# A change to a kernel

A Trainium2 kernel in raw Bass. Each change is traced through the code before it is run; then its result is given, and at the end why.

## The kernel

This version passes the check below. Parts that the changes do not touch are left out, as marked.

~~~python
from contextlib import ExitStack
import numpy as np
import concourse.bass as bass
from concourse import mybir
F32 = mybir.dt.float32
F32R = mybir.dt.float32r
I32 = mybir.dt.int32
ALU = mybir.AluOpType
ACT = mybir.ActivationFunctionType
P = 128
FEATURES = 26
VECTORS = FEATURES + 1
DIM = 128
BATCH = 2048
TILES = BATCH // P
TILES_PER_UNIT = 2
UNITS = TILES // TILES_PER_UNIT
UNIT = TILES_PER_UNIT * P
ONE_HOT = [1, 10, 13, 14, 15, 22, 0]
GATHERED = [f for f in range(FEATURES) if f not in ONE_HOT]
ONE_HOT_TABLES = len(ONE_HOT)
ORDER = [0] + [f + 1 for f in GATHERED] + [f + 1 for f in ONE_HOT]
TRANSPOSED = 1 + len(GATHERED)
PER_BANK = 4
BANKFULS = TRANSPOSED // PER_BANK
SLOT = 32
SAMPLES_PER_GROUP = P // SLOT
GROUPS = P // SAMPLES_PER_GROUP
UNIT_GROUPS = TILES_PER_UNIT * GROUPS
BATCH_GROUPS = 8
BATCHES = GROUPS // BATCH_GROUPS
ROW_STEP = VECTORS + 1
PAIR_J = VECTORS - 1
PAIR_K = (VECTORS - 1) // 2
PAIRS = VECTORS * (VECTORS - 1) // 2
PAIR_CHUNKS = 3
PAIR_ROWS = PAIRS // PAIR_CHUNKS
J_PER_CHUNK = PAIR_ROWS // PAIR_K
HIDDEN1 = 512
HIDDEN2 = 256
H1_CHUNKS = HIDDEN1 // P
H2_CHUNKS = HIDDEN2 // P
ONE_HOT_RING = 16
PREFILL = 8
BEFORE_SCORES = 10
def chunking(rows):
    chunks = -(-rows // P)
    while rows % chunks:
        chunks += 1
    return chunks, rows // chunks
def pair_rows():
    rows = []
    for c in range(PAIR_CHUNKS):
        js = range(c * J_PER_CHUNK, min((c + 1) * J_PER_CHUNK, PAIR_J))
        flat = [ROW_STEP * j + k for j in js for k in range(1, PAIR_K + 1)]
        rows += flat
    rows += [ROW_STEP * j + PAIR_K + 1 for j in range(PAIRS - PAIR_J * PAIR_K)]
    return [(x // VECTORS, x % VECTORS) for x in rows]
def top1_row_order():
    place = {}
    for n in range(VECTORS):
        for m in range(n + 1, VECTORS):
            place[n, m] = DIM + len(place)
    pairs = []
    for n, m in pair_rows():
        a, b = sorted((ORDER[n], ORDER[m]))
        pairs.append(place[a, b])
    return list(range(DIM)) + list(range(DIM + PAIRS, 2 * DIM + PAIRS)) + pairs
def dlrm_tower(nc, dense, ids, one_hot_ids, tables, w1, w2, mlp_columns, out):
    chunks_of, rows_of = zip(*(chunking(tables[f].shape[0]) for f in ONE_HOT))
    total_chunks = sum(chunks_of)
    first_chunk = [sum(chunks_of[:k]) for k in range(ONE_HOT_TABLES)]
    max_chunks = max(chunks_of)
    chunk_kinds = sorted(set(chunks_of))
    early = range(ONE_HOT_TABLES // 2 + 1)
    late = range(len(early), ONE_HOT_TABLES)
    dense_v = dense.rearrange("(p t) d -> p t d", t=TILES)
    ids_v = ids.rearrange("(p t) f -> p (t f)", t=TILES)
    out_v = out.rearrange("(p t) x -> p (t x)", t=TILES)
    w1_pairs = w1[2 * DIM :, :].rearrange("(c r) o -> r c o", r=PAIR_ROWS)
    products = nc.dram_tensor("products_scratch", [VECTORS * VECTORS, UNIT], F32).ap()
# ... lines 82 to 85 left out
    with ctx:
        def sb(name, shape, dt=F32):
            return ctx.enter_context(nc.sbuf_tensor(name, shape, dt))
        def pb(name, shape, dt=F32):
            return ctx.enter_context(nc.psum_tensor(name, shape, dt))
        def sem(name):
            return ctx.enter_context(nc.semaphore(name))
# ... lines 93 to 96 left out
        E = sb("E", [P, 2, TILES_PER_UNIT, P * SLOT])
        staging = E[:, 1, :, :].rearrange("p j x -> p (j x)").rearrange("p (c d) -> p c d", d=DIM)
        table_hi = sb("table_hi", [P, total_chunks, DIM], F32R)
        table_lo = sb("table_lo", [P, total_chunks, DIM], F32R)
        row_number_i = sb("row_number_i", [P, len(chunk_kinds), max_chunks], I32)
        row_number = sb("row_number", [P, len(chunk_kinds), max_chunks])
        ids_spread = sb("ids_spread", [P, 2, ONE_HOT_TABLES, UNIT], I32)
        one_hot = sb("one_hot", [P, ONE_HOT_RING, UNIT], F32R)
        prods = sb("prods", [P, VECTORS, UNIT_GROUPS])
        dense_t = sb("dense_t", [P, 2, SAMPLES_PER_GROUP, TILES_PER_UNIT, GROUPS])
        pairs_t = sb("pairs_t", [P, PAIR_CHUNKS, UNIT])
        w1_dense = sb("w1_dense", [P, HIDDEN1])
        w1_pair = sb("w1_pair", [P, PAIR_CHUNKS, HIDDEN1])
        w2_sb = sb("w2_sb", [P, H1_CHUNKS, HIDDEN2])
        columns = sb("columns", [P, H1_CHUNKS + 2 * H2_CHUNKS])
        b1_sb = columns[:, :H1_CHUNKS]
        b2_sb = columns[:, H1_CHUNKS : H1_CHUNKS + H2_CHUNKS]
# ... lines 114 to 134 left out
        hi_done = sem("hi_done")
        lo_done = sem("lo_done")
        row_number_done = sem("row_number_done")
        spread0_landed = sem("spread0_landed")
        spread_landed = sem("spread_landed")
        one_hot_ready = sem("one_hot_ready")
        one_hot_used = sem("one_hot_used")
        mlp_done = sem("mlp_done")
# ... lines 143 to 148 left out
        prods_stored = sem("prods_stored")
        pairs_landed = sem("pairs_landed")
        last_stored = sem("last_stored")
        last_landed = sem("last_landed")
        weights_landed = sem("weights_landed")
        w1_dense_ready = sem("w1_dense_ready")
        out_stored = sem("out_stored")
        WEIGHT_LOADS = 4
        HIDDEN = H1_CHUNKS + H2_CHUNKS
        ACC_MLP = HIDDEN + 1
        PER_UNIT = ONE_HOT_TABLES + ACC_MLP
        assert PER_UNIT % 2 == 0
        def is_unit(u, which):
            return isinstance(u, int) and u == which
        def uses_before(u):
            return (u - 1) * PER_UNIT + (ONE_HOT_TABLES + len(early))
        def lookup_use(u, k):
            if is_unit(u, 0):
                return k
            if is_unit(u, 1) and k in early:
                return ONE_HOT_TABLES + k
            if k in late:
                return uses_before(u) + (k - late.start)
            return uses_before(u - 1) + (len(late) + k + HIDDEN * (k >= 1) + (k >= 2))
        def mlp_use(u):
            if is_unit(u, UNITS - 1):
                return mlp_use(u - 1) + ACC_MLP
            return uses_before(u + 1) + (len(late) + (0 if is_unit(u, UNITS - 2) else 1))
        def any_unit(u):
            return u if isinstance(u, int) else 3
        def lookup_bank(u, k):
            return acc[lookup_use(any_unit(u), k) % 2]
        def mlp_bank(u, i):
            return acc[(mlp_use(any_unit(u)) + i) % 2]
        def scores_bank(u):
            return mlp_bank(u, HIDDEN + (0 if is_unit(u, UNITS - 2) else 1))
        READS = BATCHES * TILES_PER_UNIT // 2
        def e_out(q, j, n0, n):
            v = E[:, q, j, :].rearrange("p (g s n) -> p n s g", n=SLOT, s=SAMPLES_PER_GROUP)
            return v[:, n0 : n0 + n, :, :]
        def last_bank(j, i):
            return acc[(mlp_use(UNITS - 1) + j * ACC_MLP + i) % 2]
        def ahead(engine, count):
            if not isinstance(count, int):
                engine.compute_val(count)
            return count
        def wait(engine, semaphore, count):
            if not (isinstance(count, int) and count == 0):
                engine.wait_ge(semaphore, count)
        def all_units(engine, unit):
            unit(0, 0)
            with engine.Fori(0, UNITS // 2 - 1) as pair:
                for q in (1, 0):
                    unit(pair * 2 + (2 - q), q)
            unit(UNITS - 1, 1)
        block = ctx.enter_context(nc.Block())
        def load_pairs(engine, part, cols, landed):
            if part < PAIR_CHUNKS:
                j0 = part * J_PER_CHUNK
                j1 = min(j0 + J_PER_CHUNK, PAIR_J)
                dst = pairs_t[0 : (j1 - j0) * PAIR_K, part, cols]
                src = products_diag[j0:j1, 1 : PAIR_K + 1, cols]
            else:
                main = (PAIR_J - (PAIR_CHUNKS - 1) * J_PER_CHUNK) * PAIR_K
                dst = pairs_t[main:PAIR_ROWS, PAIR_CHUNKS - 1, cols]
                src = products_diag[0 : PAIR_ROWS - main, PAIR_K + 1, cols]
            engine.dma_start(dst, src).then_inc(landed, 16)
        def store_tile(engine, j, s, stored):
            engine.dma_start(
                products_store_tile[:, :, j, s, :],
                prods[s * SLOT : s * SLOT + VECTORS, :, j * GROUPS : (j + 1) * GROUPS],
            ).then_inc(stored, 16)
        def move_last_tile(engine, first, stored, landed):
            for b in range(2):
                engine.wait_ge(dots_read[b], UNITS * READS)
            engine.wait_ge(pairs_landed, UNITS * 64)
            for s in range(first, SAMPLES_PER_GROUP, 2):
                store_tile(engine, 1, s, stored)
            engine.wait_ge(prods_stored, UNITS * 64 + 32)
            engine.wait_ge(last_stored, 32)
            engine.wait_ge(acc_read, mlp_use(UNITS - 2) + H1_CHUNKS)
            for part in range(first, PAIR_CHUNKS + 1, 2):
                load_pairs(engine, part, slice(P, UNIT), landed)
        @block.gpsimd
        def _(pool):
            nc.gpsimd.memset(identity[:], 0.0).then_inc(identity_blank, 1)
            for kind, chunks in enumerate(chunk_kinds):
                nc.gpsimd.iota(
                    row_number_i[:, kind, :chunks], pattern=[[1, chunks]], base=0, channel_multiplier=chunks
                ).then_inc(iota_done, 1)
            pool.wait_ge(identity_blank, 1)
            nc.gpsimd.affine_select(
                out=identity[:], in_=identity[:], compare_op=ALU.not_equal, fill=1.0, base=0,
                pattern=[[-1, P]], channel_multiplier=1,
            ).then_inc(identity_ready, 1)
            pool.wait_ge(ids_landed, 16)
            def unit(u, q):
                nc.gpsimd.tensor_copy(
                    idx[:, q, :], ids_all[:, bass.ds(u * (TILES_PER_UNIT * FEATURES), TILES_PER_UNIT * FEATURES)]
                ).then_inc(idx_ready, 1)
                idx_count = ahead(pool, u + 1)
                for j in range(TILES_PER_UNIT):
                    for i, f in enumerate(GATHERED):
                        n = i + 1
                        if n == 1 or n % PER_BANK == 0:
                            pool.wait_ge(ids_landed, 16)
                            if j == 0 and n == 1:
                                pool.wait_ge(idx_ready, idx_count)
                            wait(pool, turned_done[j][n // PER_BANK], u)
                        col = j * FEATURES + f
                        pool.indirect_dma_start(
                            out=rows[:, j, n, :], out_offset=None, in_=tables[f],
                            in_offset=bass.IndirectOffsetOnAxis(ap=idx[:, q, col : col + 1], axis=0),
                        ).then_inc(rows_landed[j][n // PER_BANK], 16)
            all_units(pool, unit)
            move_last_tile(pool, 1, last_stored, last_landed)
        @block.sync
        def _(sp):
            sp.dma_start(ids_all[:], ids_v).then_inc(ids_landed, 16)
            def load_spread(u, q):
                if not (isinstance(u, int) and u < 2):
                    made_count = ahead(sp, (u - 1) * total_chunks)
                    last_count = ahead(sp, (u - 1) * 16)
                    sp.wait_ge(table_landed[0], 16)
                    sp.wait_ge(one_hot_ready, made_count)
                    sp.wait_ge(spread_landed, last_count)
                sp.dma_start(
                    ids_spread[:, q, :, :].rearrange("p k x -> p (k x)"),
                    one_hot_ids[bass.ds(u, 1), :].partition_broadcast(P),
                ).then_inc(spread0_landed if is_unit(u, 0) else spread_landed, 16)
            def load_dense(u):
                if not (is_unit(u, 0)):
                    turned_count = ahead(sp, u)
                    sp.wait_ge(table_landed[0], 16)
                    for j in range(TILES_PER_UNIT):
                        sp.wait_ge(turned_done[j][0], turned_count)
                sp.dma_start(
                    rows[:, :, 0, :], dense_v[:, bass.ds(u * TILES_PER_UNIT, TILES_PER_UNIT), :]
                ).then_inc(dense_landed, 16)
            def load_table(k):
                sp.dma_start(
                    staging[: rows_of[k], first_chunk[k] : first_chunk[k] + chunks_of[k], :],
                    tables[ONE_HOT[k]].rearrange("(r c) d -> r c d", c=chunks_of[k]),
                ).then_inc(table_landed[k], 16)
            load_table(0)
            load_spread(0, 0)
            load_table(1)
            load_dense(0)
            for k in range(2, ONE_HOT_TABLES):
                sp.wait_ge(table_landed[k - 2], 16)
                load_table(k)
            sp.wait_ge(table_landed[ONE_HOT_TABLES - 1], 16)
            load_spread(1, 1)
            sp.dma_start(
                w1_dense_parts[:], w1[0 : 2 * DIM, :].rearrange("(h p) o -> p h o", p=DIM)
            ).then_inc(weights_landed, 16)
            sp.dma_start(w1_pair[:PAIR_ROWS], w1_pairs).then_inc(weights_landed, 16)
            sp.dma_start(w2_sb[:], w2.rearrange("(c p) o -> p c o", p=P)).then_inc(weights_landed, 16)
            sp.dma_start(columns[:], mlp_columns).then_inc(weights_landed, 16)
            def unit(u, q):
                if not (is_unit(u, UNITS - 1)):
                    load_dense(u + 1)
                    load_spread(u + 2, q)
                if is_unit(u, UNITS - 1):
                    return last_unit()
                dots_count = ahead(sp, (u + 1) * READS)
                pairs_count = ahead(sp, u * 64)
                for b in range(2):
                    sp.wait_ge(dots_read[b], dots_count)
                wait(sp, pairs_landed, pairs_count)
                for s in range(SAMPLES_PER_GROUP):
                    sp.dma_start(
                        products_store[:, :, s, :], prods[s * SLOT : s * SLOT + VECTORS, :, :]
                    ).then_inc(prods_stored, 16)
                free_count = mlp_use(u - 1) + H1_CHUNKS if not (is_unit(u, 0)) else 0
                free_count = ahead(sp, free_count)
                sp.wait_ge(prods_stored, (u + 1) * 64)
                wait(sp, acc_read, free_count)
                for part in range(PAIR_CHUNKS + 1):
                    load_pairs(sp, part, slice(0, UNIT), pairs_landed)
            def last_unit():
                u = UNITS - 1
                for b in range(2):
                    sp.wait_ge(dots_read[b], u * READS + READS // 2)
                sp.wait_ge(pairs_landed, u * 64)
                for s in range(SAMPLES_PER_GROUP):
                    store_tile(sp, 0, s, prods_stored)
                sp.wait_ge(prods_stored, (u + 1) * 64)
                sp.wait_ge(acc_read, mlp_use(u - 1) + H1_CHUNKS)
                for part in range(PAIR_CHUNKS + 1):
                    load_pairs(sp, part, slice(0, P), pairs_landed)
                move_last_tile(sp, 0, prods_stored, pairs_landed)
            all_units(sp, unit)
            sp.wait_ge(acc_read, mlp_use(UNITS - 1) + TILES_PER_UNIT * ACC_MLP)
            sp.dma_start(out_v, y[:]).then_inc(out_stored, 16)
            sp.wait_ge(out_stored, 16)
        def tile_steps(u, j):
# ... lines 346 to 357 left out
            for g in range(BANKFULS):
# ... lines 359 to 361 left out
                if g == 1 and j == 1 and not is_unit(u, 0):
                    yield "scores", None
        def batch_quadrants(j, batch, b):
            g0 = j * GROUPS + batch * BATCH_GROUPS
            for s in range(SAMPLES_PER_GROUP):
                lo = s * SLOT
                src = dots[b][lo : lo + VECTORS, :, s * VECTORS : (s + 1) * VECTORS]
                dst = prods[lo : lo + VECTORS, :, g0 : g0 + BATCH_GROUPS].rearrange("p m g -> p g m")
                yield dst, src
        @block.scalar
        def _(act):
            def lookup_out(u, bank, q, k):
                act.wait_ge(one_hot_used, u * total_chunks + first_chunk[k] + chunks_of[k])
                n = TRANSPOSED + k
                for j in range(TILES_PER_UNIT):
                    dst = E[:, q, j, :].rearrange("p (g s n) -> p n s g", n=SLOT, s=SAMPLES_PER_GROUP)
                    last = nc.scalar.copy(
                        dst[:, n, :, :], bank[:, j * P : (j + 1) * P].rearrange("p (s g) -> p s g", g=GROUPS)
                    )
                last.then_inc(acc_read, 1)
            def turn_out(u, q, j, g):
                act.wait_ge(turned_done[j][g], u + 1)
                bank = (j * BANKFULS + g) % 2
                src = turned[bank][:, :, :].rearrange("p n (s g) -> p n s g", g=GROUPS)
                if g == 0:
                    nc.scalar.copy(dense_t[:, q, :, j, :], src[:, 0, :, :])
                nc.scalar.copy(e_out(q, j, g * PER_BANK, PER_BANK), src).then_inc(turned_read[bank], 1)
            def prologue_out(k):
                lookup_out(0, acc[k % 2], 0, k)
                if 1 <= k <= BANKFULS:
                    turn_out(0, 0, 0, k - 1)
            for k in range(ONE_HOT_TABLES):
                act.wait_ge(table_landed[k], 16)
                r, c, c0 = rows_of[k], chunks_of[k], first_chunk[k]
                nc.scalar.copy(
                    table_hi[:r, c0 : c0 + c, :], staging[:r, c0 : c0 + c, :]
                ).then_inc(hi_done, 1)
                if k >= 1:
                    prologue_out(k - 1)
            prologue_out(ONE_HOT_TABLES - 1)
            def hidden_out(u, done, bank, cols, after):
                act.wait_ge(weights_landed, 16 * WEIGHT_LOADS)
                n = cols.stop - cols.start
                for i in range(HIDDEN):
                    act.wait_ge(mlp_done, done + (i + 1))
                    src = bank(i)[:, :n]
                    if i < H1_CHUNKS:
                        last = nc.scalar.activation(h1[:, i, cols], src, ACT.Relu, bias=b1_sb[:, i : i + 1])
                    else:
                        c = i - H1_CHUNKS
                        if i == H1_CHUNKS:
                            wait(act, scores_done, u)
                        if n == UNIT:
                            dst = h2[:, c, :, :].rearrange("p j (s g) -> p s j g", g=GROUPS)
                            src = src.rearrange("p (s j g) -> p s j g", j=TILES_PER_UNIT, g=GROUPS)
                        else:
                            dst = h2[:, c, cols.start // P, :]
                        last = nc.scalar.activation(dst, src, ACT.Relu, bias=b2_sb[:, c : c + 1])
                    last.then_inc(acc_read, 1)
                    after(i)
            def score_out(done, bank, col, n):
                act.wait_ge(mlp_done, done + ACC_MLP)
                nc.scalar.copy(y[:, bass.ds(col, n)], bank[:, :n]).then_inc(acc_read, 1)
            def unit(u, q):
                def unit_score_out():
                    score_out((u - 1) * ACC_MLP, scores_bank(u - 1), (u - 1) * TILES_PER_UNIT, TILES_PER_UNIT)
                for j in range(TILES_PER_UNIT):
                    for kind, x in tile_steps(u, j):
                        if kind == "turn":
                            turn_out(u, q, j, x)
                        elif kind == "scores":
                            unit_score_out()
                        else:
                            to, k = x
                            lookup_out(to, lookup_bank(to, k), q if to is u else 1 - q, k)
                    if j == 0:
                        wait(act, prods_stored, u * 64)
                    for batch in range(0, BATCHES, 2):
                        act.wait_ge(dots_done[0], u * READS + ((j * BATCHES + batch) // 2 + 1))
                        for dst, src in batch_quadrants(j, batch, 0):
                            last = nc.scalar.copy(dst, src)
                        last.then_inc(dots_read[0], 1)
                    if j == 0 and not is_unit(u, 0):
                        hidden_out(
                            u - 1, (u - 1) * ACC_MLP, lambda i: mlp_bank(u - 1, i), slice(0, UNIT),
                            lambda i: turn_out(u, q, 1, i) if is_unit(u, UNITS - 1) and i < BANKFULS else None,
                        )
                    if j == 1 and is_unit(u, UNITS - 1):
                        unit_score_out()
            def last_mlp_out(j):
                done = (UNITS - 1 + j) * ACC_MLP
                hidden_out(
                    UNITS - 1 + j, done, lambda i: last_bank(j, i), slice(j * P, (j + 1) * P), lambda i: None
                )
                score_out(done, last_bank(j, ACC_MLP - 1), (UNITS - 1) * TILES_PER_UNIT + j, 1)
            all_units(act, unit)
            for j in range(TILES_PER_UNIT):
                last_mlp_out(j)
        one_hot_order = [(k, c) for k in range(ONE_HOT_TABLES) for c in range(chunks_of[k])]
        early_chunks = first_chunk[late.start]
        def ring_used(u, i):
            last = i - ONE_HOT_RING
            if last < 0:
                last = max(x for x in range(total_chunks) if x % ONE_HOT_RING == i) - total_chunks
            return u * total_chunks + last + 1
        @block.vector
        def _(dve):
            def one_hots(u, q, first, end):
                for i in range(first, end):
                    k, c = one_hot_order[i]
                    r = rows_of[k]
                    if not (is_unit(u, 0) and i < ONE_HOT_RING):
                        dve.wait_ge(one_hot_used, ring_used(u, i))
                    kind = chunk_kinds.index(chunks_of[k])
                    nc.vector.tensor_scalar(
                        one_hot[:r, i % ONE_HOT_RING, :], ids_spread[:r, q, k, :], row_number[:r, kind, c : c + 1],
                        None, ALU.is_equal,
                    ).then_inc(one_hot_ready, 1)
            def zero_pads(q):
                nc.vector.memset(
                    E[:, q, :, :].rearrange("p j (x n) -> p (j x) n", n=SLOT)[:, :, VECTORS:SLOT], 0.0
                ).then_inc(pads_zeroed, 1)
            def make_scores(mlps, read, tile):
                dve.wait_ge(acc_read, read)
                wait(dve, mlp_done, mlps * ACC_MLP)
                nc.vector.tensor_scalar(
                    scores[:, tile, :], h2[:, 0, tile, :], w3_sb[:, 0:1], None, ALU.mult
                ).then_inc(partial_scores_done, 1)
                dve.wait_ge(partial_scores_done, mlps + 1)
                nc.vector.scalar_tensor_tensor(
                    scores[:, tile, :], h2[:, 1, tile, :], w3_sb[:, 1:2], scores[:, tile, :], ALU.mult, ALU.add
                ).then_inc(scores_done, 1)
            nc.vector.memset(ones[:], 1.0).then_inc(ones_ready, 1)
            zero_pads(0)
            dve.wait_ge(iota_done, len(chunk_kinds))
            for kind, chunks in enumerate(chunk_kinds):
                nc.vector.tensor_copy(
                    row_number[:, kind, :chunks], row_number_i[:, kind, :chunks]
                ).then_inc(row_number_done, 1)
            dve.wait_ge(row_number_done, len(chunk_kinds))
            for k in range(ONE_HOT_TABLES):
                r, c, c0 = rows_of[k], chunks_of[k], first_chunk[k]
                dve.wait_ge(table_landed[k], 16)
                dve.wait_ge(hi_done, k + 1)
                nc.vector.tensor_tensor(
                    table_lo[:r, c0 : c0 + c, :], staging[:r, c0 : c0 + c, :],
                    table_hi[:r, c0 : c0 + c, :].bitcast(F32), ALU.subtract,
                ).then_inc(lo_done, 1)
                if k == 0:
                    dve.wait_ge(spread0_landed, 16)
                one_hots(0, 0, c0, c0 + c)
            dve.wait_ge(spread_landed, 16)
            one_hots(1, 1, 0, PREFILL)
            def unit(u, q):
                for j in range(TILES_PER_UNIT):
                    if j == 0 and is_unit(u, 0):
                        made = ONE_HOT_RING
                        one_hots(1, 1, PREFILL, made)
                    elif j == 0:
                        one_hots(u, q, early_chunks + PREFILL, total_chunks)
                        if not is_unit(u, UNITS - 1):
                            dve.wait_ge(spread_landed, (u + 1) * 16)
                            made = first_chunk[1]
                            one_hots(u + 1, 1 - q, 0, made)
                    else:
                        if not (is_unit(u, 0) or is_unit(u, UNITS - 1)):
                            one_hots(u + 1, 1 - q, made, made + BEFORE_SCORES)
                            made += BEFORE_SCORES
                        if not is_unit(u, 0):
                            make_scores(u - 1, mlp_use(u - 1) + HIDDEN, slice(0, TILES_PER_UNIT))
                        if not is_unit(u, UNITS - 1):
                            one_hots(u + 1, 1 - q, made, early_chunks)
                    if j == 0:
                        wait(dve, prods_stored, u * 64)
                    for batch in range(1, BATCHES, 2):
                        dve.wait_ge(dots_done[1], u * READS + ((j * BATCHES + batch) // 2 + 1))
                        for dst, src in batch_quadrants(j, batch, 1):
                            last = nc.vector.tensor_copy(dst, src)
                        last.then_inc(dots_read[1], 1)
                        if j == 1 and batch == 1 and not is_unit(u, UNITS - 1):
                            one_hots(u + 1, 1 - q, early_chunks, early_chunks + PREFILL)
                    if j == 0 and is_unit(u, 0):
                        dve.wait_ge(lo_done, ONE_HOT_TABLES)
                        zero_pads(1)
                        dve.wait_ge(weights_landed, 16 * WEIGHT_LOADS)
                        nc.vector.tensor_tensor(
                            w1_dense[:], w1_dense_parts[:, 0, :], w1_dense_parts[:, 1, :], ALU.add
                        ).then_inc(w1_dense_ready, 1)
            all_units(dve, unit)
            for j in range(TILES_PER_UNIT):
                make_scores(
                    UNITS - 1 + j, mlp_use(UNITS - 1) + j * ACC_MLP + HIDDEN, slice(j, j + 1)
                )
        @block.tensor
        def _(pe):
            def lookup(u, use, bank, k):
                c0 = first_chunk[k]
                if not (isinstance(use, int) and use < 2):
                    pe.wait_ge(acc_read, use - 1)
                for i in range(c0, c0 + chunks_of[k]):
                    r = rows_of[k]
                    pe.wait_ge(one_hot_ready, u * total_chunks + i + 1)
                    hot = one_hot[:r, i % ONE_HOT_RING, :]
                    nc.tensor.matmul(bank[:, :UNIT], table_hi[:r, i, :], hot, start=(i == c0), stop=False)
                    nc.tensor.matmul(
                        bank[:, :UNIT], table_lo[:r, i, :], hot, start=False, stop=(i == c0 + chunks_of[k] - 1)
                    ).then_inc(one_hot_used, 1)
            def turn(u, j, g):
                i = j * BANKFULS + g
                if g == 0:
                    pe.wait_ge(dense_landed, (u + 1) * 16)
                    pe.wait_ge(rows_landed[j][g], (u + 1) * (16 * (PER_BANK - 1)))
                else:
                    pe.wait_ge(rows_landed[j][g], (u + 1) * (16 * PER_BANK))
                wait(pe, turned_read[i % 2], u * BANKFULS + i // 2)
                for n in range(PER_BANK):
                    last = nc.tensor.transpose(
                        turned[i % 2][:, n, :], rows[:, j, g * PER_BANK + n, :], identity[:]
                    )
                last.then_inc(turned_done[j][g], 1)
            pe.wait_ge(identity_ready, 1)
            for k in range(ONE_HOT_TABLES):
                pe.wait_ge(lo_done, k + 1)
                lookup(0, k, acc[k % 2], k)
                if 1 <= k <= BANKFULS:
                    turn(0, 0, k - 1)
            pe.wait_ge(ones_ready, 1)
            def dot_products(u, q, j):
                if j == 0:
                    pe.wait_ge(acc_read, lookup_use(u, ONE_HOT_TABLES - 1) + 1)
                    pe.wait_ge(pads_zeroed, 1 if is_unit(u, 0) else 2)
                for b in range(2):
                    i = (j + 1) * BANKFULS
                    pe.wait_ge(turned_read[b], u * BANKFULS + (i + 1 - b) // 2)
                for batch in range(BATCHES):
                    b = batch % 2
                    wait(pe, dots_read[b], u * READS + (j * BATCHES + batch) // 2)
                    for x in range(BATCH_GROUPS):
                        at = (batch * BATCH_GROUPS + x) * P
                        four = E[:, q, j, at : at + P]
                        last = nc.tensor.matmul(
                            dots[b][: P - SLOT + VECTORS, x, : SAMPLES_PER_GROUP * VECTORS].rearrange(
                                "p (s m) -> p s m", m=VECTORS
                            ),
                            four[:, : P - SLOT + VECTORS],
                            four.rearrange("p (s m) -> p s m", m=SLOT)[:, :, :VECTORS],
                            start=True, stop=True,
                        )
                    last.then_inc(dots_done[b], 1)
            def hidden_layers(use, bank_of, pairs_count, dense_cols, cols, after):
                n = cols.stop - cols.start
                pe.wait_ge(w1_dense_ready, 1)
                pe.wait_ge(weights_landed, 16 * WEIGHT_LOADS)
                for i in range(H1_CHUNKS):
                    bank = bank_of(i)[:, :n]
                    pe.wait_ge(acc_read, use + (i - 1))
                    outs = slice(i * P, (i + 1) * P)
                    nc.tensor.matmul(bank, w1_dense[:, outs], dense_cols, start=True, stop=False)
                    if i == 0:
                        pe.wait_ge(pairs_landed, pairs_count)
                        if is_unit(pairs_count, UNITS * 64 + 32):
                            pe.wait_ge(last_landed, 32)
                    for c in range(PAIR_CHUNKS):
                        last = nc.tensor.matmul(
                            bank, w1_pair[:PAIR_ROWS, c, outs], pairs_t[:PAIR_ROWS, c, cols],
                            start=False, stop=(c == PAIR_CHUNKS - 1),
                        )
                    last.then_inc(mlp_done, 1)
                    after(i)
                for i in range(H2_CHUNKS):
                    bank = bank_of(H1_CHUNKS + i)[:, :n]
                    for c in range(H1_CHUNKS):
                        pe.wait_ge(acc_read, use + (max(c + 1, H1_CHUNKS - 1) if i == 0 else H1_CHUNKS))
                        last = nc.tensor.matmul(
                            bank, w2_sb[:, c, i * P : (i + 1) * P], h1[:, c, cols],
                            start=(c == 0), stop=(c == H1_CHUNKS - 1),
                        )
                    last.then_inc(mlp_done, 1)
                    after(H1_CHUNKS + i)
            def sum_scores(mlps, bank, tiles):
                pe.wait_ge(scores_done, mlps)
                for x, j in enumerate(tiles):
                    last = nc.tensor.matmul(bank[:, x : x + 1], scores[:, j, :], ones[:], start=True, stop=True)
                last.then_inc(mlp_done, 1)
            def unit(u, q):
                for j in range(TILES_PER_UNIT):
                    for kind, x in tile_steps(u, j):
                        if kind == "turn":
                            turn(u, j, x)
                        elif kind == "scores":
                            sum_scores(u, scores_bank(u - 1), range(TILES_PER_UNIT))
                        else:
                            to, k = x
                            lookup(to, lookup_use(to, k), lookup_bank(to, k), k)
                    dot_products(u, q, j)
                    if j == 0 and not is_unit(u, 0):
                        hidden_layers(
                            mlp_use(u - 1), lambda i: mlp_bank(u - 1, i), u * 64,
                            dense_t[:, 1 - q, :, :, :].rearrange("p s j g -> p (s j g)"), slice(0, UNIT),
                            lambda i: turn(u, 1, i) if is_unit(u, UNITS - 1) and i < BANKFULS else None,
                        )
                    if j == 1 and is_unit(u, UNITS - 1):
                        sum_scores(u, scores_bank(u - 1), range(TILES_PER_UNIT))
            all_units(pe, unit)
            for j in range(TILES_PER_UNIT):
                hidden_layers(
                    mlp_use(UNITS - 1) + j * ACC_MLP, lambda i: last_bank(j, i), UNITS * 64 + j * 32,
                    dense_t[:, 1, :, j, :], slice(j * P, (j + 1) * P), lambda i: None,
                )
                sum_scores(UNITS + j, last_bank(j, ACC_MLP - 1), range(j, j + 1))
def kernel(**inputs):
# ... lines 673 to 689 left out
    ap = {
        name: nc.dram_tensor(name, a.shape, mybir.dt.from_np(a.dtype), kind="ExternalInput").ap()
        for name, a in placed.items()
    }
    out = nc.dram_tensor("out", (BATCH, 1), F32, kind="ExternalOutput").ap()
# ... lines 695 to 701 left out
~~~

## The check

Each version is built for the chip and then run in the instruction-level simulator with its race detector on. The run must end, and the outputs must be finite and agree with the reference within bounds. A version can fail by a data race, a semaphore race, a deadlock, NaN or inf, wrong values, a read of memory that it has not written, or a refusal by the build. The simulator fills memory that was never written with NaN and refuses most reads of bytes that still belong to an earlier tile.

## Change 1, to the kernel above

~~~diff
--- before.py
+++ after.py
@@ -40,7 +40,7 @@
 HIDDEN2 = 256
 H1_CHUNKS = HIDDEN1 // P
 H2_CHUNKS = HIDDEN2 // P
-ONE_HOT_RING = 16
+ONE_HOT_RING = 12
 PREFILL = 8
 BEFORE_SCORES = 10
 def chunking(rows):
@@ -67,13 +67,14 @@
         pairs.append(place[a, b])
     return list(range(DIM)) + list(range(DIM + PAIRS, 2 * DIM + PAIRS)) + pairs
 def dlrm_tower(nc, dense, ids, one_hot_ids, tables, w1, w2, mlp_columns, out):
+    early = range(ONE_HOT_TABLES // 2 + 1)
+    late = range(len(early), ONE_HOT_TABLES)
     chunks_of, rows_of = zip(*(chunking(tables[f].shape[0]) for f in ONE_HOT))
     total_chunks = sum(chunks_of)
     first_chunk = [sum(chunks_of[:k]) for k in range(ONE_HOT_TABLES)]
+    early_chunks = first_chunk[late.start]
     max_chunks = max(chunks_of)
     chunk_kinds = sorted(set(chunks_of))
-    early = range(ONE_HOT_TABLES // 2 + 1)
-    late = range(len(early), ONE_HOT_TABLES)
     dense_v = dense.rearrange("(p t) d -> p t d", t=TILES)
     ids_v = ids.rearrange("(p t) f -> p (t f)", t=TILES)
     out_v = out.rearrange("(p t) x -> p (t x)", t=TILES)
@@ -100,13 +101,19 @@
         table_lo = sb("table_lo", [P, total_chunks, DIM], F32R)
         row_number_i = sb("row_number_i", [P, len(chunk_kinds), max_chunks], I32)
         row_number = sb("row_number", [P, len(chunk_kinds), max_chunks])
-        ids_spread = sb("ids_spread", [P, 2, ONE_HOT_TABLES, UNIT], I32)
+        ids_spread = [sb(f"ids_spread_{x}", [P, len(part), UNIT], I32) for x, part in (("early", early), ("late", late))]
         one_hot = sb("one_hot", [P, ONE_HOT_RING, UNIT], F32R)
         prods = sb("prods", [P, VECTORS, UNIT_GROUPS])
         dense_t = sb("dense_t", [P, 2, SAMPLES_PER_GROUP, TILES_PER_UNIT, GROUPS])
         pairs_t = sb("pairs_t", [P, PAIR_CHUNKS, UNIT])
+        pairs_hi = sb("pairs_hi", [P, PAIR_CHUNKS, UNIT], F32R)
+        pairs_lo = sb("pairs_lo", [P, PAIR_CHUNKS, UNIT], F32R)
         w1_dense = sb("w1_dense", [P, HIDDEN1])
-        w1_pair = sb("w1_pair", [P, PAIR_CHUNKS, HIDDEN1])
+        w1_pair_hi = sb("w1_pair_hi", [P, PAIR_CHUNKS, HIDDEN1], F32R)
+        w1_pair_lo = sb("w1_pair_lo", [P, PAIR_CHUNKS, HIDDEN1], F32R)
+        w1_pair = prods[:].rearrange("p m x -> p (m x)")[:PAIR_ROWS, : PAIR_CHUNKS * HIDDEN1].rearrange(
+            "p (c o) -> p c o", c=PAIR_CHUNKS
+        )
         w2_sb = sb("w2_sb", [P, H1_CHUNKS, HIDDEN2])
         columns = sb("columns", [P, H1_CHUNKS + 2 * H2_CHUNKS])
         b1_sb = columns[:, :H1_CHUNKS]
@@ -135,8 +142,7 @@
         hi_done = sem("hi_done")
         lo_done = sem("lo_done")
         row_number_done = sem("row_number_done")
-        spread0_landed = sem("spread0_landed")
-        spread_landed = sem("spread_landed")
+        spread_landed = [sem(f"spread_landed_{x}") for x in ("early", "late")]
         one_hot_ready = sem("one_hot_ready")
         one_hot_used = sem("one_hot_used")
         mlp_done = sem("mlp_done")
@@ -151,7 +157,10 @@
         last_stored = sem("last_stored")
         last_landed = sem("last_landed")
         weights_landed = sem("weights_landed")
-        w1_dense_ready = sem("w1_dense_ready")
+        w1_hi_done = sem("w1_hi_done")
+        w1_ready = sem("w1_ready")
+        pairs_hi_done = sem("pairs_hi_done")
+        pairs_ready = sem("pairs_ready")
         out_stored = sem("out_stored")
         WEIGHT_LOADS = 4
         HIDDEN = H1_CHUNKS + H2_CHUNKS
@@ -218,6 +227,19 @@
                 products_store_tile[:, :, j, s, :],
                 prods[s * SLOT : s * SLOT + VECTORS, :, j * GROUPS : (j + 1) * GROUPS],
             ).then_inc(stored, 16)
+        def pairs_hi_out(engine, mlps, cols):
+            if mlps_landed := (UNITS * 64 + 32 if is_unit(mlps, UNITS) else None):
+                engine.wait_ge(pairs_landed, mlps_landed)
+                engine.wait_ge(last_landed, 32)
+            else:
+                engine.wait_ge(pairs_landed, (mlps + 1) * 64)
+            nc.scalar.copy(pairs_hi[:PAIR_ROWS, :, cols], pairs_t[:PAIR_ROWS, :, cols]).then_inc(pairs_hi_done, 1)
+        def pairs_lo_out(engine, mlps, cols):
+            engine.wait_ge(pairs_hi_done, mlps + 1)
+            nc.vector.tensor_tensor(
+                pairs_lo[:PAIR_ROWS, :, cols], pairs_t[:PAIR_ROWS, :, cols],
+                pairs_hi[:PAIR_ROWS, :, cols].bitcast(F32), ALU.subtract,
+            ).then_inc(pairs_ready, 1)
         def move_last_tile(engine, first, stored, landed):
             for b in range(2):
                 engine.wait_ge(dots_read[b], UNITS * READS)
@@ -265,17 +287,16 @@
         @block.sync
         def _(sp):
             sp.dma_start(ids_all[:], ids_v).then_inc(ids_landed, 16)
-            def load_spread(u, q):
-                if not (isinstance(u, int) and u < 2):
-                    made_count = ahead(sp, (u - 1) * total_chunks)
-                    last_count = ahead(sp, (u - 1) * 16)
+            def load_spread(u, part):
+                if not is_unit(u, 0):
+                    made_count = ahead(sp, u * total_chunks if part else (u - 1) * total_chunks + early_chunks)
                     sp.wait_ge(table_landed[0], 16)
                     sp.wait_ge(one_hot_ready, made_count)
-                    sp.wait_ge(spread_landed, last_count)
+                first, tables_here = (late.start, len(late)) if part else (0, len(early))
                 sp.dma_start(
-                    ids_spread[:, q, :, :].rearrange("p k x -> p (k x)"),
-                    one_hot_ids[bass.ds(u, 1), :].partition_broadcast(P),
-                ).then_inc(spread0_landed if is_unit(u, 0) else spread_landed, 16)
+                    ids_spread[part][:].rearrange("p k x -> p (k x)"),
+                    one_hot_ids[bass.ds(u, 1), first * UNIT : (first + tables_here) * UNIT].partition_broadcast(P),
+                ).then_inc(spread_landed[part], 16)
             def load_dense(u):
                 if not (is_unit(u, 0)):
                     turned_count = ahead(sp, u)
@@ -293,22 +314,24 @@
             load_table(0)
             load_spread(0, 0)
             load_table(1)
+            load_spread(0, 1)
             load_dense(0)
             for k in range(2, ONE_HOT_TABLES):
                 sp.wait_ge(table_landed[k - 2], 16)
                 load_table(k)
             sp.wait_ge(table_landed[ONE_HOT_TABLES - 1], 16)
-            load_spread(1, 1)
+            load_spread(1, 0)
             sp.dma_start(
                 w1_dense_parts[:], w1[0 : 2 * DIM, :].rearrange("(h p) o -> p h o", p=DIM)
             ).then_inc(weights_landed, 16)
-            sp.dma_start(w1_pair[:PAIR_ROWS], w1_pairs).then_inc(weights_landed, 16)
+            sp.dma_start(w1_pair, w1_pairs).then_inc(weights_landed, 16)
             sp.dma_start(w2_sb[:], w2.rearrange("(c p) o -> p c o", p=P)).then_inc(weights_landed, 16)
             sp.dma_start(columns[:], mlp_columns).then_inc(weights_landed, 16)
             def unit(u, q):
                 if not (is_unit(u, UNITS - 1)):
+                    load_spread(u + 1, 1)
                     load_dense(u + 1)
-                    load_spread(u + 2, q)
+                    load_spread(u + 2, 0)
                 if is_unit(u, UNITS - 1):
                     return last_unit()
                 dots_count = ahead(sp, (u + 1) * READS)
@@ -398,6 +421,8 @@
                 ).then_inc(hi_done, 1)
                 if k >= 1:
                     prologue_out(k - 1)
+            act.wait_ge(weights_landed, 16 * WEIGHT_LOADS)
+            nc.scalar.copy(w1_pair_hi[:PAIR_ROWS], w1_pair).then_inc(w1_hi_done, 1)
             prologue_out(ONE_HOT_TABLES - 1)
             def hidden_out(u, done, bank, cols, after):
                 act.wait_ge(weights_landed, 16 * WEIGHT_LOADS)
@@ -434,13 +459,17 @@
                         else:
                             to, k = x
                             lookup_out(to, lookup_bank(to, k), q if to is u else 1 - q, k)
-                    if j == 0:
-                        wait(act, prods_stored, u * 64)
+                    if j == 0 and is_unit(u, 0):
+                        act.wait_ge(w1_ready, 1)
+                    elif j == 0:
+                        act.wait_ge(prods_stored, u * 64)
                     for batch in range(0, BATCHES, 2):
                         act.wait_ge(dots_done[0], u * READS + ((j * BATCHES + batch) // 2 + 1))
                         for dst, src in batch_quadrants(j, batch, 0):
                             last = nc.scalar.copy(dst, src)
                         last.then_inc(dots_read[0], 1)
+                        if j == 0 and batch == 0 and not is_unit(u, 0):
+                            pairs_hi_out(act, u - 1, slice(0, UNIT))
                     if j == 0 and not is_unit(u, 0):
                         hidden_out(
                             u - 1, (u - 1) * ACC_MLP, lambda i: mlp_bank(u - 1, i), slice(0, UNIT),
@@ -450,6 +479,7 @@
                         unit_score_out()
             def last_mlp_out(j):
                 done = (UNITS - 1 + j) * ACC_MLP
+                pairs_hi_out(act, UNITS - 1 + j, slice(j * P, (j + 1) * P))
                 hidden_out(
                     UNITS - 1 + j, done, lambda i: last_bank(j, i), slice(j * P, (j + 1) * P), lambda i: None
                 )
@@ -458,7 +488,6 @@
             for j in range(TILES_PER_UNIT):
                 last_mlp_out(j)
         one_hot_order = [(k, c) for k in range(ONE_HOT_TABLES) for c in range(chunks_of[k])]
-        early_chunks = first_chunk[late.start]
         def ring_used(u, i):
             last = i - ONE_HOT_RING
             if last < 0:
@@ -466,7 +495,7 @@
             return u * total_chunks + last + 1
         @block.vector
         def _(dve):
-            def one_hots(u, q, first, end):
+            def one_hots(u, first, end):
                 for i in range(first, end):
                     k, c = one_hot_order[i]
                     r = rows_of[k]
@@ -474,7 +503,8 @@
                         dve.wait_ge(one_hot_used, ring_used(u, i))
                     kind = chunk_kinds.index(chunks_of[k])
                     nc.vector.tensor_scalar(
-                        one_hot[:r, i % ONE_HOT_RING, :], ids_spread[:r, q, k, :], row_number[:r, kind, c : c + 1],
+                        one_hot[:r, i % ONE_HOT_RING, :],
+                        ids_spread[k in late][:r, k - late.start if k in late else k, :], row_number[:r, kind, c : c + 1],
                         None, ALU.is_equal,
                     ).then_inc(one_hot_ready, 1)
             def zero_pads(q):
@@ -507,48 +537,58 @@
                     table_lo[:r, c0 : c0 + c, :], staging[:r, c0 : c0 + c, :],
                     table_hi[:r, c0 : c0 + c, :].bitcast(F32), ALU.subtract,
                 ).then_inc(lo_done, 1)
-                if k == 0:
-                    dve.wait_ge(spread0_landed, 16)
-                one_hots(0, 0, c0, c0 + c)
-            dve.wait_ge(spread_landed, 16)
-            one_hots(1, 1, 0, PREFILL)
+                if k in (early.start, late.start):
+                    dve.wait_ge(spread_landed[k in late], 16)
+                one_hots(0, c0, c0 + c)
+            dve.wait_ge(weights_landed, 16 * WEIGHT_LOADS)
+            dve.wait_ge(w1_hi_done, 1)
+            nc.vector.tensor_tensor(
+                w1_pair_lo[:PAIR_ROWS], w1_pair, w1_pair_hi[:PAIR_ROWS].bitcast(F32), ALU.subtract
+            ).then_inc(w1_ready, 1)
+            dve.wait_ge(spread_landed[0], 2 * 16)
+            one_hots(1, 0, PREFILL)
             def unit(u, q):
                 for j in range(TILES_PER_UNIT):
                     if j == 0 and is_unit(u, 0):
                         made = ONE_HOT_RING
-                        one_hots(1, 1, PREFILL, made)
+                        one_hots(1, PREFILL, made)
                     elif j == 0:
-                        one_hots(u, q, early_chunks + PREFILL, total_chunks)
+                        one_hots(u, early_chunks + PREFILL, total_chunks)
                         if not is_unit(u, UNITS - 1):
-                            dve.wait_ge(spread_landed, (u + 1) * 16)
+                            dve.wait_ge(spread_landed[0], (u + 2) * 16)
                             made = first_chunk[1]
-                            one_hots(u + 1, 1 - q, 0, made)
+                            one_hots(u + 1, 0, made)
                     else:
                         if not (is_unit(u, 0) or is_unit(u, UNITS - 1)):
-                            one_hots(u + 1, 1 - q, made, made + BEFORE_SCORES)
+                            one_hots(u + 1, made, made + BEFORE_SCORES)
                             made += BEFORE_SCORES
                         if not is_unit(u, 0):
                             make_scores(u - 1, mlp_use(u - 1) + HIDDEN, slice(0, TILES_PER_UNIT))
                         if not is_unit(u, UNITS - 1):
-                            one_hots(u + 1, 1 - q, made, early_chunks)
-                    if j == 0:
-                        wait(dve, prods_stored, u * 64)
+                            one_hots(u + 1, made, early_chunks)
+                    if j == 0 and is_unit(u, 0):
+                        dve.wait_ge(w1_ready, 1)
+                    elif j == 0:
+                        dve.wait_ge(prods_stored, u * 64)
                     for batch in range(1, BATCHES, 2):
                         dve.wait_ge(dots_done[1], u * READS + ((j * BATCHES + batch) // 2 + 1))
                         for dst, src in batch_quadrants(j, batch, 1):
                             last = nc.vector.tensor_copy(dst, src)
                         last.then_inc(dots_read[1], 1)
+                        if j == 0 and batch == 1 and not is_unit(u, 0):
+                            pairs_lo_out(dve, u - 1, slice(0, UNIT))
                         if j == 1 and batch == 1 and not is_unit(u, UNITS - 1):
-                            one_hots(u + 1, 1 - q, early_chunks, early_chunks + PREFILL)
+                            dve.wait_ge(spread_landed[1], (u + 2) * 16)
+                            one_hots(u + 1, early_chunks, early_chunks + PREFILL)
                     if j == 0 and is_unit(u, 0):
                         dve.wait_ge(lo_done, ONE_HOT_TABLES)
                         zero_pads(1)
-                        dve.wait_ge(weights_landed, 16 * WEIGHT_LOADS)
                         nc.vector.tensor_tensor(
                             w1_dense[:], w1_dense_parts[:, 0, :], w1_dense_parts[:, 1, :], ALU.add
-                        ).then_inc(w1_dense_ready, 1)
+                        ).then_inc(w1_ready, 1)
             all_units(dve, unit)
             for j in range(TILES_PER_UNIT):
+                pairs_lo_out(dve, UNITS - 1 + j, slice(j * P, (j + 1) * P))
                 make_scores(
                     UNITS - 1 + j, mlp_use(UNITS - 1) + j * ACC_MLP + HIDDEN, slice(j, j + 1)
                 )
@@ -608,9 +648,9 @@
                             start=True, stop=True,
                         )
                     last.then_inc(dots_done[b], 1)
-            def hidden_layers(use, bank_of, pairs_count, dense_cols, cols, after):
+            def hidden_layers(use, bank_of, mlps, dense_cols, cols, after):
                 n = cols.stop - cols.start
-                pe.wait_ge(w1_dense_ready, 1)
+                pe.wait_ge(w1_ready, 2)
                 pe.wait_ge(weights_landed, 16 * WEIGHT_LOADS)
                 for i in range(H1_CHUNKS):
                     bank = bank_of(i)[:, :n]
@@ -618,14 +658,14 @@
                     outs = slice(i * P, (i + 1) * P)
                     nc.tensor.matmul(bank, w1_dense[:, outs], dense_cols, start=True, stop=False)
                     if i == 0:
-                        pe.wait_ge(pairs_landed, pairs_count)
-                        if is_unit(pairs_count, UNITS * 64 + 32):
-                            pe.wait_ge(last_landed, 32)
+                        pe.wait_ge(pairs_ready, mlps + 1)
                     for c in range(PAIR_CHUNKS):
-                        last = nc.tensor.matmul(
-                            bank, w1_pair[:PAIR_ROWS, c, outs], pairs_t[:PAIR_ROWS, c, cols],
-                            start=False, stop=(c == PAIR_CHUNKS - 1),
-                        )
+                        pairs_of = [(w1_pair_hi, pairs_hi), (w1_pair_lo, pairs_hi), (w1_pair_hi, pairs_lo)]
+                        for w, x in pairs_of:
+                            last = nc.tensor.matmul(
+                                bank, w[:PAIR_ROWS, c, outs], x[:PAIR_ROWS, c, cols],
+                                start=False, stop=(c == PAIR_CHUNKS - 1 and x is pairs_lo),
+                            )
                     last.then_inc(mlp_done, 1)
                     after(i)
                 for i in range(H2_CHUNKS):
@@ -656,7 +696,7 @@
                     dot_products(u, q, j)
                     if j == 0 and not is_unit(u, 0):
                         hidden_layers(
-                            mlp_use(u - 1), lambda i: mlp_bank(u - 1, i), u * 64,
+                            mlp_use(u - 1), lambda i: mlp_bank(u - 1, i), u - 1,
                             dense_t[:, 1 - q, :, :, :].rearrange("p s j g -> p (s j g)"), slice(0, UNIT),
                             lambda i: turn(u, 1, i) if is_unit(u, UNITS - 1) and i < BANKFULS else None,
                         )
@@ -665,7 +705,7 @@
             all_units(pe, unit)
             for j in range(TILES_PER_UNIT):
                 hidden_layers(
-                    mlp_use(UNITS - 1) + j * ACC_MLP, lambda i: last_bank(j, i), UNITS * 64 + j * 32,
+                    mlp_use(UNITS - 1) + j * ACC_MLP, lambda i: last_bank(j, i), UNITS - 1 + j,
                     dense_t[:, 1, :, j, :], slice(j * P, (j + 1) * P), lambda i: None,
                 )
                 sum_scores(UNITS + j, last_bank(j, ACC_MLP - 1), range(j, j + 1))
~~~

### Trace

**Step 1. Inventory, in diff order.**
- `ONE_HOT_RING` 16 → 12: slots of `one_hot`, `ring_used`, and `made` in unit 0.
- `early`, `late`, `early_chunks` move up.
- `ids_spread` becomes two single-buffered tensors, early and late.
- New `pairs_hi`, `pairs_lo`, `w1_pair_hi`, `w1_pair_lo` in F32R; `w1_pair` becomes a view of `prods`.
- Semaphores: `spread_landed` becomes a pair; `w1_dense_ready` goes; `w1_hi_done`, `w1_ready`, `pairs_hi_done`, `pairs_ready` come.
- New `pairs_hi_out` (ACT) and `pairs_lo_out` (DVE).
- SP: `load_spread(u, part)` with new counts and order.
- ACT: weight split before the last prologue output; `w1_ready` wait; pair split at batch 0 and in the tail.
- DVE: `one_hots` loses `q`; new spread waits; weight and pair residuals.
- PE: `w1_ready` at 2, `pairs_ready`, three F32R products per pair chunk.

**Step 2. Ring of 12.** For i ≥ 12 the wait is `one_hot_used` ≥ u·T + i − 11, meaning chunk i − 12 has been used. For i < 12 it names the largest x in the previous unit with x % 12 == i. Both are the slot's previous reader, so no overwrite is unordered.

Can DVE block before something PE needs? In a steady unit, the use numbers place the late lookups and early table 0 before the hidden layers. DVE makes these first. Then `made + BEFORE_SCORES` asks at most for use of chunk made − 3, already consumed with table 0. The eight of `PREFILL` ask for use up to early_chunks − 5, and the early lookups precede the last table's use. Ten and eight both fit in 12.

Unit 0 has `made = ONE_HOT_RING`, now 12. If PE needed more than 12 chunks of unit 1 before the dots of tile 0, DVE would sit at `dots_done[1]` and hang. The table sizes and `tile_steps` are left out (kernel, tile_steps), so this remains open, with no printed line showing such a need.

**Step 3. Spread buffers.** Early loads: unit 0 gives `spread_landed[0]` 16; `load_spread(1, 0)` waits `one_hot_ready` ≥ early_chunks, so every unit 0 early read is done. DVE then waits `2 * 16`. In unit u, SP loads u + 2 after (u + 1)·T + early_chunks; that count follows DVE's wait at (u + 2)·16, so only one load per semaphore is in flight. Middle trip u = 3: the load for 5 waits 4T + early_chunks; DVE in unit 4 waits 96, which is loads 0 to 5. Correct.

Late loads: unit u loads u + 1 after (u + 1)·T, all chunks of u made. DVE waits (u + 2)·16 before late chunks of u + 1. In the prologue, k = 4 waits part 1 at 16, k = 0 waits part 0. `ids_spread[k in late]` indexes 0 or 1, with k − 4 inside the late tensor.

Last trip u = 6 loads early ids of unit 8. The old text also called `load_spread(u + 2, q)` at u = 6 over the full row, so row 8 was already read; the new column slice lies inside it. The declaration is left out.

**Step 4. Does SP order deadlock?** DVE in unit u, j = 1, batch 1 waits the late load for u + 1. SP issues that first in unit u, before `load_dense`. It gets there after unit u − 1's pair loads, which need only `acc_read` at mlp u − 2 and stored products of u − 1. Its own count (u + 1)·T is made by DVE in j = 0. No cycle.

**Step 5. `w1_pair` over `prods`.** `prods` has 27·64 = 1728 words per partition; the view needs 3·512 = 1536 on 117 partitions. Who writes it first, and can the dots overwrite it? The DMA fills it; ACT waits all 64 of `weights_landed` and copies hi; DVE waits `w1_hi_done` and makes lo, giving `w1_ready` 1. Both engines wait `w1_ready` ≥ 1 before unit 0's batch writes. The second increment comes later from DVE with `w1_dense`, and PE waits for 2. The addition's removed weights wait is covered by the earlier DVE wait. The storage of `w1_dense_parts` is left out.

**Step 6. Prologue cycle.** ACT stops for weights before `prologue_out(6)`. SP's weights need early one-hots of unit 0. DVE makes them as PE consumes; PE's lookup 6 needs `acc_read` ≥ 5, from outputs 0 to 4, earlier on ACT. DVE's wait for `w1_hi_done` follows all its unit 0 one-hots. PE needs no sixth output to finish lookup 6. The chain proceeds.

**Step 7. Pair split.** u = 1: ACT waits `pairs_landed` 64, increments `pairs_hi_done` to 1; DVE waits 1, subtracts, `pairs_ready` 1; PE waits (u − 1) + 1 = 1. u = 7 gives 7. Tail: mlps 7 waits 512, mlps 8 waits 544 and `last_landed` 32; the counters become 8 and 9. SP gives 448 + 64 = 512, then 32 more only after its wait at 512.

Can new DMAs overwrite `pairs_t` under ACT or DVE now that these are its readers? SP waits `acc_read` at mlp_use(u − 1) + 4; those reads follow `mlp_done`, after PE's wait on `pairs_ready`, after both readers. Can ACT overwrite `pairs_hi` under PE? ACT's `hidden_out` already waited all six `mlp_done` of that mlp. `pairs_lo` is covered through `pairs_hi_done`. The tail writes disjoint columns.

Could ACT's early stop hold up the pairs? They depend on unit u − 1's dots and SP loads, and those counters complete in unit u − 1. ACT has already incremented `dots_read[0]` for batch 0.

**Step 8. Operands and arithmetic.** ACT and DVE write SBUF F32R, as the table split does; no PSUM is involved. The residual uses `.bitcast(F32)`. hi·hi + lo·hi + hi·lo omits only lo·lo. `start=True` is on the dense F32 product alone; `stop` is true only for c = 2 and `x is pairs_lo`. The Trainium skill's PSUM page says that a matmul without `first_mm` adds where the bits are set; all these products address the same columns and rows. The Trainium skill does not say whether F32 and F32R may share a group, but the accumulator is FP32 in either case.

**Step 9. Space.** Per partition: ids −7168, ring −4096, pairs +6144, weights +6144: +1024 bytes. The total cannot be formed from the printed lines.

**Step 10. Weighing.** No certain fault appears. Open points are unit 0's 12 prefetched chunks and the extra 1 KiB. The riskiest access is `w1_pair` inside `prods`, closed by `act.wait_ge(w1_ready, 1)` and its DVE twin. The forecast is a pass.

Verdict before the run: it passes the check (chance of passing: 82 in 100).

### Result

The version passed the check.

## Why change 1 passed

A near version failed with a data race:

~~~text
RaceCondition: Single-core race (core 0)
WRITE(prods) without proper synchronization with prior op READ(prods) which is DVE instruction #70, but this WRITE is only synchronized with DVE instructions through #69.
Prior Instruction I-1442 : DVE TensorTensor wait:S[w1_hi_done]>=1 out=[dt.float32r@w1_pair_lo_set:[[1536, 117], [1, 1536]]] in=[dt.float32@prods_set:[[1728, 117], [1, 1536]], dt.float32@w1_pair_hi_set:[[1536, 117], [1, 1536]]] op=AluOpType.subtract  update:S[w1_ready]++1
Current Instruction I-1469 : DVE TensorCopy wait:S[dots_done1]>=1 out=[dt.float32@prods_set+8:[[1728, 27], [1, 8], [64, 27]]] in=[dt.float32@dots1_set:[[1024, 27], [128, 8], [1, 27]]] 
~~~

From that version to this one:

~~~diff
--- before.py
+++ after.py
@@ -567,6 +567,8 @@
                         if not is_unit(u, UNITS - 1):
                             one_hots(u + 1, made, early_chunks)
-                    if j == 0:
-                        wait(dve, prods_stored, u * 64)
+                    if j == 0 and is_unit(u, 0):
+                        dve.wait_ge(w1_ready, 1)
+                    elif j == 0:
+                        dve.wait_ge(prods_stored, u * 64)
                     for batch in range(1, BATCHES, 2):
                         dve.wait_ge(dots_done[1], u * READS + ((j * BATCHES + batch) // 2 + 1))
~~~

`w1_pair` is a view of `prods`: 1536 of its 1728 words per partition, on 117 partitions. The DMA fills it, ACT copies it to `w1_pair_hi`, and DVE subtracts to get `w1_pair_lo`. Unit 0's batch copies then overwrite it. ACT needs `act.wait_ge(w1_ready, 1)` because the last reader is DVE. DVE needs the same wait although that reader is its own instruction: between these two instructions the checker takes no order from DVE's queue.

The near version lacked only the DVE wait; at u = 0 its old `wait(dve, prods_stored, u * 64)` is skipped. Its message names the pair: I-1442, the subtraction reading `prods`, and I-1469, the first `dots1` copy writing it. `dots_done1` >= 1 vouches for DVE only through #69, while the read is #70. The added `dve.wait_ge(w1_ready, 1)` waits on the increment that I-1442 itself carries, so the read is complete before the write.

The rule is the message's. The Trainium skill's VectorE page measures same-engine read-after-write as unsafe but reports no test of this write-after-read, and says both that the next op does not start until the pipe empties and that an op which is not held starts earlier. Harm on a chip from the near version is not run.

In the kernel before the change, `w1_pair` had its own tensor, so no such pair existed.

The trace in hindsight. The forecast was right. Step 5 decided it: it asked whether the dots can overwrite the view and closed this with both engines' wait on `w1_ready`; step 10 named the DVE twin. It did not spell out that DVE must wait on its own read. Recounted: 27·64 = 1728, 3·512 = 1536, lookup 6 waits for 5 reads, tail pair counts 512 and 544, space +1024 bytes. Steps 2 and 9 left doubts resting on left-out table sizes, `tile_steps` and allocations; the pass settles that the 12-slot ring does not hang and that the extra space fits.

To carry over. When a buffer is reused as temporary storage for another tensor, check that each engine overwriting it has a wait or an explicit drain that covers every temporary read, even where that read was issued earlier on the same engine.
